# A change to a kernel

A Trainium2 kernel in raw Bass. Each change is traced through the code before it is run; then its result is given, and at the end why.

## The inputs

From the reference program:

~~~python
kernel_name = 'mk_decoder_preln_d2_seqx_r4_84fe50'
~~~

The reference program's inputs, by name, type and shape:

~~~text
x: float32 [8, 256, 512]
ctx_512: float32 [8, 256, 128]
L0_attn_Wq: float32 [512, 512]
L0_attn_bq: float32 [512]
L0_attn_Wk: float32 [512, 512]
L0_attn_bk: float32 [512]
L0_attn_Wv: float32 [512, 512]
L0_attn_bv: float32 [512]
L0_attn_Wo: float32 [512, 512]
L0_attn_bo: float32 [512]
L0_ffn_w_gate: float32 [2048, 512]
L0_ffn_w_up: float32 [2048, 512]
L0_ffn_w_down: float32 [512, 2048]
L1_attn_Wx: float32 [512, 288]
L1_attn_Wg: float32 [512, 512]
L1_attn_bg: float32 [512]
L1_attn_Wo: float32 [512, 512]
L1_attn_A: float32 [32, 128]
L1_attn_Dp: float32 [32]
L1_xattn_Wq: float32 [512, 512]
L1_xattn_Wkv_expand: float32 [1024, 128]
L1_xattn_Wout: float32 [512, 512]
L1_ffn_W: float32 [512, 512]
L1_ffn_gate_w: float32 [8, 512]
L1_ffn_A: float32 [8, 16, 512]
L1_ffn_B: float32 [8, 512, 16]
~~~

## The kernel

This version passes the check below. Parts that the changes do not touch are left out, as marked.

~~~python
from contextlib import ExitStack
import concourse.bass as bass
from concourse import mybir
F32 = mybir.dt.float32
BF16 = mybir.dt.bfloat16
F16 = mybir.dt.float16
FP8 = mybir.dt.float8e4
I32 = mybir.dt.int32
ALU = mybir.AluOpType
ACT = mybir.ActivationFunctionType
AX = mybir.AxisListType
P = 128
EPS = 1e-5
MASKED = -1e30
# ... lines 15 to 20 stand in the diff
        self.engine, self.sem, self.n = engine, sem, 0
    def __call__(self, instruction):
# ... lines 23 to 25 left out
    def wait(self, mark=None):
        self.engine.wait_ge(self.sem, self.n if mark is None else mark)
class Banks:
    def __init__(self, engine):
        self.engine, self.reader = engine, {}
# ... lines 31 to 34 left out
    def read_by(self, b, sem, value):
        self.reader[b] = (sem, value)
# ... lines 37 to 39 left out
class Split:
    def __init__(self, high, low):
        self.high, self.low = high, low
    def view(self, f):
        return Split(f(self.high), f(self.low))
def product_terms(stationary, moving):
    return ((stationary.high, moving.high), (stationary.high, moving.low), (stationary.low, moving.high))
def build(nc, x, ctx_rows, ctx_cols, A, F, M, G, Xd, out):
    B, S, D = x.shape
    DC = D // P
    TT = S // P
    L = ctx_cols.shape[1]
    PAIRS = B // 2
    H1, HD1 = 16, 32
    H2, HD2, KV2 = 32, 16, 8
    I = F["gate"].shape[0]
    FB = I // 512
    FC = I // P
    NH, N = M["Wx_delta"].shape[1] // 2, P
# ... lines 59 to 61 left out
    top = ExitStack()
    with top:
        def sb(stack, name, shape, dt=F32):
            return stack.enter_context(nc.sbuf_tensor(name, shape, dt))
        numbers = []
        def sem(name, stack=top):
            semaphore = stack.enter_context(nc.semaphore(name))
            numbers.append(semaphore.num)
            return semaphore
# ... lines 71 to 79 left out
        bank = [top.enter_context(nc.psum_tensor(f"bank{i}", [P, 512], F32)) for i in range(8)]
        bank16 = [b[:, :].bitcast(BF16) for b in bank]
        bankh = [b[:, :].bitcast(F16) for b in bank]
        def product(out, pairs, start=True, stop=True):
            terms = [t for pair in pairs for t in product_terms(*pair)]
            for i, (a_, b_) in enumerate(terms):
                last = nc.tensor.matmul(out, a_, b_, start=(start and i == 0), stop=(stop and i == len(terms) - 1))
            return last
        def split_weight(stack, name, shape):
            return Split(sb(stack, name + "_h", shape, F16), sb(stack, name + "_l", shape, F16))
        ident = sb(top, "ident", [P, P])
        ident16 = sb(top, "ident16", [P, P], BF16)
# ... lines 92 to 98 stand in the diff
        XN = [sb(top, f"XN{s}", [P, TT, D]) for s in range(2)]
        XT = [Split(sb(top, f"XH{s}", [P, DC, S], F16), sb(top, f"XL{s}", [P, DC, S], F16))
              for s in range(2)]
        stats = sb(top, "stats", [P, TT, 6])
        mv = [sb(top, f"mv{s}", [P, TT, 2]) for s in range(2)]
        var = [sb(top, f"var{s}", [P, TT]) for s in range(2)]
        rstd = [sb(top, f"rstd{s}", [P, TT]) for s in range(2)]
        QKS = [sb(top, f"QKS{s}", [P, 4 * DC * S], F16) for s in range(2)]
        QK = [Split(*(QKS[s][:, i * 2 * DC * S:(i + 1) * 2 * DC * S].rearrange("p (c a k) -> p c a k", c=DC, a=2)
# ... lines 108 to 115 stand in the diff
        done_dve, done_act, done_pool = sem("done_dve"), sem("done_act"), sem("done_pool")
        setup = sem("setup")
        with nc.Block() as block:
            @block.gpsimd
            def _(pool):
                own = Own(pool, done_pool)
                own(nc.gpsimd.memset(ident[:], 0.0))
                own(nc.gpsimd.memset(ident16[:], 0.0))
                own(nc.gpsimd.memset(identh[:], 0.0))
                own(nc.gpsimd.memset(hide_qk[:], 0.0))
# ... lines 126 to 135 stand in the diff
                for m in (ident, ident16, identh):
                    own(nc.gpsimd.affine_select(out=m[:], in_=m[:], compare_op=ALU.not_equal, fill=1.0, base=0,
                                                pattern=[[-1, P]], channel_multiplier=1))
                own(nc.gpsimd.affine_select(out=hide_qk[:], in_=hide_qk[:], compare_op=ALU.is_ge, fill=MASKED,
# ... lines 140 to 150 stand in the diff
                self.rstd_ready = sem(f"{name}_rstd_ready", st)
                self.xn_ready = sem(f"{name}_xn_ready", st)
                self.xt_ps = sem(f"{name}_xt_ps", st)
                self.xh_ready = sem(f"{name}_xh_ready", st)
                self.xt_ready = sem(f"{name}_xt_ready", st)
        def dve_norm(dve, own, n, s):
            for t in range(TT):
                own(nc.vector.bn_stats(stats[:, t, :], X[s][:, t, :]))
            own.wait()
            for t in range(TT):
                own(nc.vector.bn_aggr(mv[s][:, t, :], stats[:, t, :]))
            own.wait()
            nc.vector.tensor_scalar_add(var[s][:], mv[s][:, :, 1], EPS).then_inc(n.var_ready, 1)
            dve.wait_ge(n.rstd_ready, s + 1)
            for t in range(TT):
                nc.vector.tensor_scalar(XN[s][:, t, :], X[s][:, t, :], mv[s][:, t, 0:1], rstd[s][:, t:t + 1],
                                        ALU.subtract, ALU.mult).then_inc(n.xn_ready, 1)
        def pool_norm(pool, n, s):
            pool.wait_ge(n.var_ready, s + 1)
            nc.gpsimd.tensor_tensor(rstd[s][:], var[s][:], minus_half[:], ALU.pow).then_inc(n.rstd_ready, 1)
# ... lines 171 to 184 left out
        def dve_transposed(dve, s, xh_ready, xt_ready):
            for t in range(TT):
                dve.wait_ge(xh_ready, TT * s + t + 1)
                cols = slice(t * P, (t + 1) * P)
# ... lines 189 to 198 stand in the diff
                self.v_ps = sem(f"{name}_v_ps", st)
                self.vh_ready = sem(f"{name}_vh_ready", st)
# ... lines 201 to 209 stand in the diff
                self.pl_ready = sem(f"{name}_pl_ready", st)
                self.pv_done = sem(f"{name}_pv_done", st)
                self.o_ready = sem(f"{name}_o_ready", st)
                self.ot_ps = sem(f"{name}_ot_ps", st)
                self.oh_ready = sem(f"{name}_oh_ready", st)
                self.ot_ready = sem(f"{name}_ot_ready", st)
                self.y_ps = sem(f"{name}_y_ps", st)
                self.bias_done = sem(f"{name}_bias_done", st)
                self.x_done = sem(f"{name}_x_done", st)
            UNITS = 12
            def pe_front(self, pe, banks, s):
# ... lines 221 to 234 left out
                for t in range(TT):
# ... lines 236 to 240 left out
                    product(bank[t][:, :], [(src(k).view(lambda t_: t_[:, cols]), self.wv.view(lambda t_: t_[:, k, :]))
                                            for k in range(steps)], start=(self.bv is None)).then_inc(self.v_ps, 1)
                    banks.read_by(t, self.v_ready, TT * s + t + 1)
                pe.wait_ge(self.qk_ready, DC * s + DC)
                for u in range(self.UNITS):
                    b, j = 2 + u % 2, u % 4
                    rows = slice(32 * j, 32 * j + 32)
# ... lines 248 to 254 left out
                    else:
# ... lines 256 to 259 left out
                        last = nc.tensor.matmul(
                            bank[b][:, :].rearrange("p (c k) -> p c k", c=2)[:, :, P:S], ident16[:],
                            broadcast(hide_qk[:, :], 1, 2), start=False, stop=True)
                    last.then_inc(self.s_ps, 1)
                    banks.read_by(b, self.s_max, self.UNITS * s + u + 1)
            LAG = 3
# ... lines 266 to 291 stand in the diff
                    banks.read_by(b, self.p_ready, n + 1)
                def values(n):
                    s, h = n // H1, n % H1
# ... lines 295 to 306 left out
                def project(s):
                    for t in range(TT):
                        pe.wait_ge(self.ot_ready, TT * s + t + 1)
                        banks.take(2 + t)
                        cols = slice(t * P, (t + 1) * P)
                        product(bank[2 + t][:, :], [(XT[s].view(lambda t_: t_[:, c, cols]),
# ... lines 313 to 321 stand in the diff
                    if n == self.TURN:
                        pe_transpose(pe, banks, 0, XN, self.o_ready, lambda t: DC, self.ot_ps, self.ot_ready)
                    if n == self.TURN + 3:
                        project(0)
                for n in range(2 * H1 - self.LAG, 2 * H1):
# ... lines 327 to 329 left out
            def act_front(self, act, s):
                n = self.n
                act_transposed(act, s, n.xt_ps, n.xh_ready)
                for c in range(DC):
# ... lines 334 to 338 left out
                    else:
                        nc.scalar.activation(QK[s].high[:, c, 0, :], bank[b][:, 0:S], ACT.Identity,
                                             bias=self.bq[:, c:c + 1])
                        nc.scalar.activation(QK[s].high[:, c, 1, :], bank[b][:, S:2 * S], ACT.Identity,
                                             bias=self.bk[:, c:c + 1]).then_inc(self.qh_ready, 1)
                for t in range(TT):
                    act.wait_ge(self.v_ps, TT * s + t + 1)
# ... lines 346 to 356 stand in the diff
                    nc.scalar.activation(PR[n % 4][:, 0:S + P], bank[4 + n % 2][:, 0:S + P], ACT.Exp,
                                         scale=HD1 ** -0.5).then_inc(self.p_ready, 1)
# ... lines 359 to 361 left out
            def dve_front(self, dve, own, s):
                dve_norm(dve, own, self.n, s)
                dve_transposed(dve, s, self.n.xh_ready, self.n.xt_ready)
                for c in range(DC):
                    b = 6 + c % 2
                    dve.wait_ge(self.qh_ready, DC * s + c + 1)
                    if self.bq is None:
                        nc.vector.tensor_tensor(QK[s].low[:, c, :, :],
                                                bank[b][:, :].rearrange("p (a k) -> p a k", a=2),
                                                QK[s].high[:, c, :, :], ALU.subtract).then_inc(self.qk_ready, 1)
                    else:
                        nc.vector.scalar_tensor_tensor(QK[s].low[:, c, 0, :], bank[b][:, 0:S], self.bq[:, c:c + 1],
                                                       QK[s].high[:, c, 0, :], ALU.add, ALU.subtract)
                        nc.vector.scalar_tensor_tensor(QK[s].low[:, c, 1, :], bank[b][:, S:2 * S],
                                                       self.bk[:, c:c + 1], QK[s].high[:, c, 1, :], ALU.add,
                                                       ALU.subtract).then_inc(self.qk_ready, 1)
                for t in range(TT):
                    dve.wait_ge(self.vh_ready, TT * s + t + 1)
                    nc.vector.tensor_tensor(V1[s][:, t, :, 1, 0:HD1], bank[t][:, :].rearrange("p (h d) -> p h d", h=H1),
                                            V1[s][:, t, :, 0, 0:HD1], ALU.subtract).then_inc(self.v_ready, 1)
                for u in range(self.UNITS):
                    b, j = 2 + u % 2, u % 4
                    dve.wait_ge(self.s_ps, self.UNITS * s + u + 1)
                    heads = NM[s][:, :, 0:H1].rearrange("p t (c j) -> p t c j", j=4)
                    if u < 4:
                        nc.vector.tensor_reduce(heads[:, 0, :, j], bank[b][:, :].rearrange("p (c k) -> p c k", c=DC),
                                                AX.X, ALU.max, negate=True).then_inc(self.s_max, 1)
                    else:
                        c = 2 * ((u - 4) // 4)
# ... lines 391 to 401 stand in the diff
                    dve.wait_ge(self.pv_done, 4 * C + 4)
                    o = bank[6 + C % 2][:, 0:TT * 4 * (HD1 + 1)].rearrange("p (t j d) -> p t j d", t=TT, j=4)
# ... lines 404 to 406 left out
                    own.wait()
                    nc.vector.tensor_tensor(
                        XN[s][:, :, c * P:(c + 1) * P].rearrange("p t (j d) -> p t j d", j=4), o[:, :, :, 0:HD1],
                        broadcast(RS[:, :, 0:4], 3, HD1), ALU.mult).then_inc(self.o_ready, 1)
                def residual(s):
                    if self.bo is not None:
                        dve.wait_ge(self.bias_done, s + 1)
                    for t in range(TT):
# ... lines 415 to 420 stand in the diff
                        dve.wait_ge(self.pv_done, n - 3)
                    cols = slice(0, S + P)
                    nc.vector.tensor_tensor(PX[n % 4].low[:, cols], PR[n % 4][:, cols], PX[n % 4].high[:, cols],
                                            ALU.subtract).then_inc(self.pl_ready, 1)
# ... lines 425 to 429 left out
                        residual(0)
                normalise(2 * DC - 1)
# ... lines 432 to 443 stand in the diff
                    if n >= 4:
                        pool.wait_ge(self.pv_done, n - 3)
                    nc.gpsimd.tensor_scalar(PX[n % 4].high[:, 0:S + P], PR[n % 4][:, 0:S + P], 1.0, 0.0, ALU.mult,
                                            ALU.add).then_inc(self.ph_ready, 1)
        class Loader:
            def __init__(self, st, name, items, stage):
                self.items = items
                self.stage = stage
                self.loaded = [sem(f"{name}_loaded{i}", st) for i in range(len(stage))]
                self.high_ready = sem(f"{name}_high", st)
                self.low_ready = sem(f"{name}_low", st)
            def staged(self, i):
                dst = self.items[i][0].high
# ... lines 457 to 462 left out
            def sp(self, sp):
                for i, (_, src) in enumerate(self.items):
                    n = len(self.stage)
                    if i >= n:
                        sp.wait_ge(self.low_ready, i - n + 1)
                    sp.dma_start(self.staged(i), src).then_inc(self.loaded[i % n], 16)
            def act(self, act):
                for i, (w, _) in enumerate(self.items):
                    n = len(self.stage)
                    act.wait_ge(self.loaded[i % n], 16 * (i // n + 1))
                    nc.scalar.copy(w.high, self.staged(i)).then_inc(self.high_ready, 1)
            def dve(self, dve):
                for i, (w, _) in enumerate(self.items):
                    dve.wait_ge(self.high_ready, i + 1)
                    nc.vector.tensor_tensor(w.low, self.staged(i), w.high, ALU.subtract).then_inc(self.low_ready, 1)
        def whole(w):
            return w.view(lambda t_: t_[:, :, :] if len(t_.shape) == 3 else t_[:, :])
        l0 = ExitStack()
        with l0:
            wq, wk, wv, wo = (split_weight(l0, f"l0_{n}", [P, DC, D]) for n in ("wq", "wk", "wv", "wo"))
            bq, bk = (sb(l0, f"l0_{n}", [P, DC]) for n in ("bq", "bk"))
            bv, bo = split_weight(l0, "l0_bv", [P, D]), sb(l0, "l0_bo", [P, D])
# ... lines 485 to 489 left out
            with quant:
# ... lines 491 to 512 left out
                with nc.Block() as block:
                    @block.sync
                    def _(sp):
                        loader.sp(sp)
                        for i, (src, _, _) in enumerate(units):
                            if i >= 2:
                                sp.wait_ge(raw_free, i - 1)
                            dst = raw[i % 2][:, :].rearrange("p (a k) -> p a k", a=src.shape[1])
                            sp.dma_start(dst, src).then_inc(raw_in[i % 2], 16)
                    @block.scalar
                    def _(act):
# ... lines 524 to 527 left out
                        for i, (_, name, g) in enumerate(units):
                            for half in range(2):
                                act.wait_ge(w_ps, 2 * i + half + 1)
                                src = bank16[(2 * i + half) % 4]
                                if name == "down":
                                    dst = down16[:, 8 * half:8 * half + 8, g * P:(g + 1) * P]
                                    src = src.rearrange("p (k n) -> p k n", k=8)
                                else:
                                    w = gate16 if name == "gate" else up16
                                    dst = w[:, 2 * half:2 * half + 2, g * 512:(g + 1) * 512]
# ... lines 538 to 559 left out
                    def _(dve):
                        own = Own(dve, done_dve)
                        loader.dve(dve)
                        for i in range(U):
# ... lines 564 to 568 left out
                            own.wait()
                            own(nc.vector.tensor_scalar(q_max[:], q_max[:], TINY, HUGE, ALU.max, ALU.min))
                            own.wait()
                            own(nc.vector.tensor_scalar(q_e[:].bitcast(I32), q_max[:].bitcast(I32), EXPONENT, None,
                                                        ALU.bitwise_and))
                            own.wait()
# ... lines 575 to 577 left out
                            own.wait()
                            nc.vector.tensor_tensor(blocks(qy), blocks(src), broadcast(q_inv[:], 2, BLOCK),
                                                    ALU.mult).then_inc(raw_free, 1)
# ... lines 581 to 583 left out
                            own.wait()
                            own(nc.vector.tensor_scalar(qc[:], qc[:], 1.0, ALIGN / 2, ALU.max, ALU.mult))
                            own.wait()
                            own(nc.vector.tensor_tensor(qy[:], qy[:], qc[:], ALU.add))
                            own.wait()
                            own(nc.vector.tensor_tensor(qy[:], qy[:], qc[:], ALU.subtract))
                            own.wait()
                            own(nc.vector.tensor_scalar(qy[:], qy[:], 6.0, -6.0, ALU.min, ALU.max))
                            own.wait()
                            if i >= 2:
                                dve.wait_ge(w_ps, 2 * (i - 1))
                            nc.vector.tensor_tensor(blocks(w16[i % 2]), blocks(qy), broadcast(q_sc[:], 2, BLOCK),
                                                    ALU.mult).then_inc(w16_ready, 1)
                            dve.wait_ge(w16_ready, i + 1)
                        own.wait()
                        dve.sem_clear(done_dve)
            clear(numbers[before:])
# ... lines 601 to 619 stand in the diff
                def _(pool):
                    for s in range(2):
                        nc.gpsimd.memset(V2[s][:], 0.0).then_inc(prep, 1)
                    nc.gpsimd.memset(low_rows[:], 0.0).then_inc(prep, 1)
                    pool.wait_ge(prep, 3)
                    for s in range(2):
                        nc.gpsimd.memset(V2[s][:, :, :, 0, HD2:HD2 + 1], 1.0).then_inc(prep, 1)
                    for i, r in enumerate((32, 96)):
# ... lines 628 to 635 stand in the diff
                x_in="SP: X", ctx_in="SP: KR", val_in="SP: V2", krh_ready="", ks_ready="", xs_ready="DVE: XS",
                qs_ps="PE: 8 of 32 transposed", qs_ready="ACT: they are in QS", vh_ready="", v_ready="", ph_ready="", pl_ready="", s_ps="PE: scores [query, key] of a pair of heads",
                s_max="DVE: their maxima", nm_ready="", nm_ps="", nmt_ready="", st_ps="", p_ready="", pv_done="",
                o_ready="DVE: a chunk of 8 heads normalised", x_done="Pool: X updated")
            c2s = {n: sem(f"xattn_{n}", l0) for n in names}
            fs = {n: sem(f"ffn_{n}", l0) for n in (
                "xq_ready", "xqt_ps", "xqt_ready", "gu_ps", "silu_ready", "in_done", "iq_ready", "iqt_ps",
                "iqt_ready", "down_ps", "x_done")}
            stored = sem("l0_stored", l0)
            loop_sems = numbers[first:]
            def quantise(dve, own, src, nb, dst):
# ... lines 647 to 650 left out
                own.wait()
                own(nc.vector.tensor_scalar(m, m, TINY, HUGE, ALU.max, ALU.min))
                own.wait()
                own(nc.vector.tensor_scalar(e.bitcast(I32), m.bitcast(I32), EXPONENT, None, ALU.bitwise_and))
                own.wait()
# ... lines 656 to 658 left out
                own.wait()
                own(nc.vector.tensor_tensor(blocks(Z8[:, 0:n]), blocks(src), broadcast(inv, 2, BLOCK), ALU.mult,
                                            saturate=False))
                own.wait()
                own(nc.vector.tensor_scalar(Z16[:, 0:n], Z8[:, 0:n], 7.5 / 64, -7.5 / 64, ALU.min, ALU.max))
                own.wait()
                return nc.vector.tensor_tensor(blocks(dst), blocks(Z16[:, 0:n]), broadcast(sc, 2, BLOCK), ALU.mult)
            with nc.Fori(0, PAIRS) as it:
                with nc.Block() as block:
                    @block.sync
                    def _(sp):
                        for s in range(2):
                            n = 2 * it + s
                            sp.dma_start(X[s][:, :, :], x[bass.ds(n, 1)].rearrange("a (t p) d -> p (a t) d", p=P)
                                         ).then_inc(c2s["x_in"], 16)
                            sp.wait_ge(c2s["x_in"], 16 * (s + 1))
                            for t in range(TT):
# ... lines 676 to 681 stand in the diff
                                sp.wait_ge(c2s["ks_ready"], s)
                            for u in range(P // HD2):
                                sp.dma_start(KR[HD2 * u:HD2 * (u + 1), :, :],
                                             ctx_cols[bass.ds(n, 1)].rearrange("a (g d) k -> (a d) g k", d=HD2)
                                             ).then_inc(c2s["ctx_in"], 16)
                        for s in range(2):
                            n = 2 * it + s
                            sp.wait_ge(fs["x_done"], TT * s + TT)
                            sp.dma_start(Xd[bass.ds(n, 1)].rearrange("a (t p) d -> p (a t) d", p=P), X[s][:, :, :]
                                         ).then_inc(stored, 16)
                        sp.wait_ge(stored, 32)
                    @block.tensor
                    def _(pe):
# ... lines 695 to 698 left out
                        def x_front(s):
# ... lines 700 to 712 left out
                            for u in range(32):
                                t, g, i, b = u // 16, (u % 16) // 2, u % 2, 2 + u % 2
                                rows = slice(64 * i, 64 * i + 64)
# ... lines 716 to 732 left out
                        def x_scores(n):
                            s, h, b = n // H2, n % H2, 4 + n % 2
                            g, pair, i = h // 4, h // 2, h % 2
                            rows = slice(64 * i, 64 * i + 64)
# ... lines 737 to 877 left out
                    def _(dve):
# ... lines 879 to 883 left out
                        for s in range(2):
# ... lines 885 to 896 left out
                            part = lambda t, i: XS[:, t, :, :].rearrange("p h (a r d) -> p h a r d", a=2, r=2)[
# ... lines 898 to 951 left out
                        def product(T):
                            for fb in range(FB):
                                g = T * FB + fb
                                dve.wait_ge(fs["silu_ready"], g + 1)
                                if fb == 0:
                                    own.wait()
                                nc.vector.tensor_tensor(IN[T % 2][:, fb * 512:(fb + 1) * 512], SG[g % 2][:, :],
                                                        bank[4 + g % 2][:, :], ALU.mult).then_inc(fs["in_done"], 1)
                            dve.wait_ge(fs["in_done"], (T + 1) * FB)
                            if T:
                                dve.wait_ge(fs["iqt_ps"], 2 * T)
                            else:
                                dve.wait_ge(fs["xqt_ps"], 2 * TT)
                                dve.wait_ge(fs["xq_ready"], 2)
                            quantise(dve, own, IN[T % 2][:, :], I // BLOCK, IQ[T % 2][:, :]
                                     ).then_inc(fs["iq_ready"], 1)
                            dve.wait_ge(fs["iq_ready"], T + 1)
# ... lines 969 to 978 left out
                        own.wait()
                        dve.sem_clear(done_dve)
                    @block.gpsimd
# ... lines 982 to 987 stand in the diff
                        def add_mixed(s):
# ... lines 989 to 1003 left out
        l1 = ExitStack()
        with l1:
# ... lines 1006 to 1012 left out
            xq_w = split_weight(l1, "xq_w", [P, DC, D])
            xkv_w = split_weight(l1, "xkv_w", [P, 2, D])
            xo_w = split_weight(l1, "xo_w", [P, DC, D])
# ... lines 1016 to 1021 left out
            BT = [split_weight(l1, f"BT{s}", [P, S]) for s in range(2)]
            CS = [sb(l1, f"CS{s}", [P, S]) for s in range(2)]
            db = [sb(l1, f"db{s}", [2 * NH, S], F16) for s in range(2)]
            pickh = sb(l1, "pickh", [2 * NH, NH, P], F16)
# ... lines 1026 to 1032 stand in the diff
            GT = [sb(l1, f"GT{s}", [P, TT, D]) for s in range(2)]
            LG = sb(l1, "LG", [P, TT, E])
            m1, m2 = sb(l1, "m1", [P, TT]), sb(l1, "m2", [P, TT])
            t1, t2, pick1, pick2, ex = (sb(l1, n, [P, TT, E]) for n in ("t1", "t2", "pick1", "pick2", "ex"))
# ... lines 1037 to 1042 left out
            with prep1:
# ... lines 1044 to 1050 left out
              with nc.Block() as block:
                @block.sync
                def _(sp):
                    loader.sp(sp)
                    sp.wait_ge(loader.low_ready, len(loader.items))
                @block.scalar
                def _(act):
                    pairs = [(A_T[:, :], M["A"]), (g_b[:, :], M["bg"].partition_broadcast(P)),
                             (d_p[:, :], M["Dp"].partition_broadcast(P))]
                    for dst, src in pairs:
                        act.dma_start(dst, src).then_inc(w1_in, 16)
# ... lines 1062 to 1064 left out
                def _(pool):
                    nc.gpsimd.memset(pickh[:], 0.0).then_inc(pickh_made, 1)
                    for fold in range(2):
                        pool.wait_ge(pickh_made, fold + 1)
                        nc.gpsimd.affine_select(out=pickh[:], in_=pickh[:], compare_op=ALU.not_equal, fill=1.0,
                                                base=-NH * fold, pattern=[[-1, NH], [0, P]],
                                                channel_multiplier=1).then_inc(pickh_made, 1)
                @block.vector
                def _(dve):
# ... lines 1074 to 1077 left out
                    for i in range(2):
                        nc.vector.memset(DA[i][:, :, 0:1], 0.0).then_inc(done_dve, 1)
# ... lines 1080 to 1083 left out
            x_in, ctx_in = sem("l1_x_in", l1), sem("l1_ctx_in", l1)
            nm_ = Norm(l1, "ssm")
            ms = {n: sem(f"ssm_{n}", l1) for n in (
                "bc_ps", "bc_ready", "b_low_ready", "db_ps", "dbh_ready", "db_ready", "gate_ps", "gate_z", "gate_ready",
                "z_ps", "w_ready", "e_ready", "l_ready", "delta_ready", "da_ready", "dd_ready", "hs_ready",
# ... lines 1089 to 1096 stand in the diff
            stored = sem("l1_stored", l1)
            loop_sems = numbers[first:]
            with nc.Fori(0, PAIRS) as it:
                with nc.Block() as block:
                    @block.sync
                    def _(sp):
                        for s in range(2):
                            n = 2 * it + s
                            sp.dma_start(X[s][:, :, :], Xd[bass.ds(n, 1)].rearrange("a (t p) d -> p (a t) d", p=P)
                                         ).then_inc(x_in, 16)
                            sp.wait_ge(x_in, 16 * (s + 1))
                            if s:
# ... lines 1109 to 1114 stand in the diff
                            sp.dma_start(out[bass.ds(n, 1)].rearrange("a (t p) d -> p (a t) d", p=P), X[s][:, :, :]
                                         ).then_inc(stored, 16)
                        sp.wait_ge(stored, 32)
# ... lines 1118 to 1284 left out
                    def _(dve):
# ... lines 1286 to 1419 left out
                        own.wait()
                        dve.sem_clear(done_dve)
                    @block.gpsimd
                    def _(pool):
                        for s in range(2):
                            pool_norm(pool, nm_, s)
                        for s in range(2):
                            pool.wait_ge(nm_.xt_ps, TT * s + TT)
                            nc.gpsimd.tensor_tensor(
# ... lines 1429 to 1431 left out
                                ALU.mult).then_inc(ms["skip_ready"], 1)
                        def square(G):
                            pool.wait_ge(ms["delta_ready"], G + 1)
                            if G >= 2:
                                pool.wait_ge(ms["hs_ready"], G - 1)
                            nc.gpsimd.tensor_tensor(DD[G % 2][:, :, :], Zs[G % 3][:, :, :], Zs[G % 3][:, :, :],
                                                    ALU.mult).then_inc(ms["dd_ready"], 1)
                        def times_c(G):
                            heads = HS[G % 2][:, HG // 2:HG, :]
                            pool.wait_ge(ms["hs_ready"], G + 1)
# ... lines 1442 to 1444 left out
                        for G in range(2 * NG):
                            if G >= 1:
                                times_c(G - 1)
                            if G + 1 < 2 * NG:
                                square(G + 1)
# ... lines 1450 to 1455 stand in the diff
                clear(loop_sems)
def kernel(**inputs):
# ... lines 1458 to 1467 left out
    B, S, D = w["x"].shape
# ... lines 1469 to 1474 left out
    F = {n: dram(f"f_{n}", w[f"L0_ffn_w_{n}"]) for n in ("gate", "up", "down")}
# ... lines 1476 to 1489 left out
~~~

## The check

Each version is built for the chip and then run in the instruction-level simulator with its race detector on. The run must end, and the outputs must be finite and agree with the reference within bounds. A version can fail by a data race, a semaphore race, a deadlock, NaN or inf, wrong values, a read of memory that it has not written, or a refusal by the build. The simulator fills memory that was never written with NaN and refuses most reads of bytes that still belong to an earlier tile.

## Change 1, to the kernel above

~~~diff
--- before.py
+++ after.py
@@ -15,6 +15,7 @@
 EXPONENT = 0x7F800000
 BLOCK = 32
 TINY, HUGE = 2.0 ** -100, 2.0 ** 120
+RANGE = 256.0
 ALIGN = 1.5 * 2.0 ** 23
 class Own:
     def __init__(self, engine, sem):
@@ -92,7 +93,6 @@
         identh = sb(top, "identh", [P, P], F16)
         hide_qk = sb(top, "hide_qk", [P, P], BF16)
         hide_kq = sb(top, "hide_kq", [P, P], BF16)
-        pick = sb(top, "pick", [P, 32, P], BF16)
         minus_half = sb(top, "minus_half", [P, TT])
         ones = sb(top, "ones", [P, 1])
         X = [sb(top, f"X{s}", [P, TT, D]) for s in range(2)]
@@ -108,8 +108,8 @@
                       for i in range(2))) for s in range(2)]
         V1 = [sb(top, f"V1{s}", [P, TT, H1, 2, HD1 + 1], F16) for s in range(2)]
         NM = [sb(top, f"NM{s}", [P, TT, 32]) for s in range(2)]
-        NMH = [sb(top, f"NMH{s}", [P, TT, 4, 32], BF16) for s in range(2)]
-        NMT = [sb(top, f"NMT{s}", [P, S], BF16) for s in range(2)]
+        NQ = [Split(sb(top, f"NQH{s}", [32, S], F16), sb(top, f"NQL{s}", [32, S], F16))
+              for s in range(2)]
         PR = [sb(top, f"PR{i}", [P, 512]) for i in range(4)]
         PX = [Split(sb(top, f"PH{i}", [P, 512], F16), sb(top, f"PL{i}", [P, 512], F16)) for i in range(4)]
         RS = sb(top, "RS", [P, TT, 8])
@@ -126,10 +126,9 @@
                 own(nc.gpsimd.memset(hide_kq[:], 0.0))
                 own(nc.gpsimd.memset(minus_half[:], -0.5))
                 own(nc.gpsimd.memset(ones[:], 1.0))
-                own(nc.gpsimd.memset(pick[:], 0.0))
                 for s in range(2):
                     own(nc.gpsimd.memset(V1[s][:], 0.0))
-                    own(nc.gpsimd.memset(NMH[s][:], 0.0))
+                    own(nc.gpsimd.memset(NM[s][:], 0.0))
                 own.wait()
                 for s in range(2):
                     own(nc.gpsimd.memset(V1[s][:, :, :, 0, HD1:HD1 + 1], 1.0))
@@ -140,11 +139,7 @@
                                             base=0, pattern=[[-1, P]], channel_multiplier=1))
                 own(nc.gpsimd.affine_select(out=hide_kq[:], in_=hide_kq[:], compare_op=ALU.is_ge, fill=MASKED,
                                             base=0, pattern=[[1, P]], channel_multiplier=-1))
-                for third in range(4):
-                    own(nc.gpsimd.affine_select(out=pick[:], in_=pick[:], compare_op=ALU.not_equal, fill=1.0,
-                                                base=-32 * third, pattern=[[-1, 32], [0, P]],
-                                                channel_multiplier=1))
-                    own.wait()
+                own.wait()
         class Norm:
             def __init__(self, st, name):
                 self.var_ready = sem(f"{name}_var_ready", st)
@@ -189,10 +184,15 @@
                 nc.vector.tensor_tensor(XT[s].low[:, :, cols], bank[t][:, :].rearrange("p (c k) -> p c k", c=DC),
                                         XT[s].high[:, :, cols], ALU.subtract).then_inc(xt_ready, 1)
         class Causal:
-            def __init__(self, st, name, wq, wk, wv, wo, bq=None, bk=None, bv=None, bo=None, cross=False):
+            def __init__(self, st, name, stack, wq, wk, wv, wo, bq=None, bk=None, bv=None, bo=None, cross=False,
+                         free=None):
                 self.n = Norm(st, name)
                 self.wq, self.wk, self.wv, self.wo = wq, wk, wv, wo
                 self.bq, self.bk, self.bv, self.bo, self.cross = bq, bk, bv, bo, cross
+                self.stack, self.free = stack, free
+                self.stack_in = sem(f"{name}_stack_in", st)
+                self.max_in = sem(f"{name}_max_in", st)
+                self.rest_ready = sem(f"{name}_rest_ready", st)
                 self.qk_ps = sem(f"{name}_qk_ps", st)
                 self.qh_ready = sem(f"{name}_qh_ready", st)
                 self.qk_ready = sem(f"{name}_qk_ready", st)
@@ -201,9 +201,9 @@
                 self.v_ready = sem(f"{name}_v_ready", st)
                 self.s_ps = sem(f"{name}_s_ps", st)
                 self.s_max = sem(f"{name}_s_max", st)
-                self.nm_ready = sem(f"{name}_nm_ready", st)
                 self.nm_ps = sem(f"{name}_nm_ps", st)
-                self.nmt_ready = sem(f"{name}_nmt_ready", st)
+                self.nqh_ready = sem(f"{name}_nqh_ready", st)
+                self.nq_ready = sem(f"{name}_nq_ready", st)
                 self.st_ps = sem(f"{name}_st_ps", st)
                 self.p_ready = sem(f"{name}_p_ready", st)
                 self.ph_ready = sem(f"{name}_ph_ready", st)
@@ -266,26 +266,23 @@
             TURN = H1 + 5
             def pe_back(self, pe, banks):
                 def maxima(s):
-                    pe.wait_ge(self.nm_ready, s + 1)
+                    pe.wait_ge(self.s_max, self.UNITS * (s + 1))
                     banks.take(s)
                     for t in range(TT):
-                        last = nc.tensor.transpose(bank16[s][:, t * P:(t + 1) * P],
-                                                   NMH[s][:, t, :, :].rearrange("p a h -> p (a h)"), ident16[:])
+                        last = nc.tensor.transpose(bank[s][0:32, t * P:(t + 1) * P], NM[s][:, t, :], ident[:])
                     last.then_inc(self.nm_ps, 1)
-                    banks.read_by(s, self.nmt_ready, s + 1)
-                    pe.wait_ge(self.nmt_ready, s + 1)
-                    pe.wait_ge(self.v_ready, TT * s + TT)
+                    banks.read_by(s, self.nq_ready, s + 1)
                 def scores(n):
                     s, h, b = n // H1, n % H1, 4 + n % 2
-                    c, j = h // 4, h % 4
-                    rows = slice(32 * j, 32 * j + 32)
+                    if h == 0:
+                        pe.wait_ge(self.stack_in, 16 * 24 * (s + 1))
+                        pe.wait_ge(self.max_in, 16 * 2 * (s + 1))
+                        pe.wait_ge(self.rest_ready, 2 * s + 2)
+                        pe.wait_ge(self.v_ready, TT * s + TT)
                     banks.take(b)
-                    q, k = (QK[s].view(lambda t_: t_[rows, c, i, :]) for i in range(2))
-                    product(bank[b][:, 0:S], [(k.view(lambda t_: t_[:, 0:P]), q)], stop=False)
-                    product(bank[b][:, S:S + P], [(k.view(lambda t_: t_[:, P:S]), q.view(lambda t_: t_[:, P:S]))],
-                            start=False, stop=False)
-                    nc.tensor.matmul(bank[b][:, 0:S], pick[:, h, :], NMT[s][:, :], start=False, stop=False)
-                    nc.tensor.matmul(bank[b][:, S:S + P], pick[:, h, :], NMT[s][:, P:S], start=False, stop=False)
+                    q, k = self.stack[s][:, 0, h, :], self.stack[s][:, 1, h, :]
+                    nc.tensor.matmul(bank[b][:, 0:S], k[:, 0:P], q, start=True, stop=False)
+                    nc.tensor.matmul(bank[b][:, S:S + P], k[:, P:S], q[:, P:S], start=False, stop=False)
                     diagonal = bank[b][:, :].rearrange("p (a k) -> p a k", a=2)[:, :, 0:P]
                     nc.tensor.matmul(diagonal, ident16[:], broadcast(hide_kq[:, :], 1, 2), start=False,
                                      stop=True).then_inc(self.st_ps, 1)
@@ -313,9 +310,9 @@
                                                      self.wo.view(lambda t_: t_[:, c, :])) for c in range(DC)]
                                 ).then_inc(self.y_ps, 1)
                         banks.read_by(2 + t, self.x_done, TT * s + t + 1)
+                for s in range(2):
+                    maxima(s)
                 for n in range(2 * H1):
-                    if n % H1 == 0:
-                        maxima(n // H1)
                     scores(n)
                     if n >= self.LAG:
                         values(n - self.LAG)
@@ -346,11 +343,10 @@
                     nc.scalar.copy(V1[s][:, t, :, 0, 0:HD1], bank[t][:, :].rearrange("p (h d) -> p h d", h=H1)
                                    ).then_inc(self.vh_ready, 1)
             def act_back(self, act):
+                for s in range(2):
+                    act.wait_ge(self.nm_ps, s + 1)
+                    nc.scalar.mul(NQ[s].high[:, :], bank[s][0:32, 0:S], 1 / RANGE).then_inc(self.nqh_ready, 1)
                 for n in range(2 * H1):
-                    s, h = n // H1, n % H1
-                    if h == 0:
-                        act.wait_ge(self.nm_ps, s + 1)
-                        nc.scalar.copy(NMT[s][:, :], bank16[s][:, 0:S]).then_inc(self.nmt_ready, 1)
                     act.wait_ge(self.st_ps, n + 1)
                     if n >= 4:
                         act.wait_ge(self.pl_ready, n - 3)
@@ -391,11 +387,6 @@
                         nc.vector.tensor_reduce(heads[:, 1, c:c + 2, j],
                                                 bank[b][:, :].rearrange("p (c k) -> p c k", c=2),
                                                 AX.X, ALU.max, negate=True).then_inc(self.s_max, 1)
-                dve.wait_ge(self.s_max, self.UNITS * s + self.UNITS)
-                own(nc.vector.tensor_copy(NMH[s][:, :, 0, 0:H1], NM[s][:, :, 0:H1]))
-                own.wait()
-                nc.vector.tensor_tensor(NMH[s][:, :, 1, 0:H1], NM[s][:, :, 0:H1], NMH[s][:, :, 0, 0:H1],
-                                        ALU.subtract).then_inc(self.nm_ready, 1)
             def dve_back(self, dve, own):
                 def normalise(C):
                     s, c = C // DC, C % DC
@@ -415,6 +406,10 @@
                         dve.wait_ge(self.y_ps, TT * s + t + 1)
                         nc.vector.tensor_tensor(X[s][:, t, :], X[s][:, t, :], bank[2 + t][:, :],
                                                 ALU.add).then_inc(self.x_done, 1)
+                for s in range(2):
+                    dve.wait_ge(self.nqh_ready, s + 1)
+                    nc.vector.scalar_tensor_tensor(NQ[s].low[:, :], bank[s][0:32, 0:S], 1 / RANGE, NQ[s].high[:, :],
+                                                   ALU.mult, ALU.subtract).then_inc(self.nq_ready, 1)
                 for n in range(2 * H1):
                     dve.wait_ge(self.ph_ready, n + 1)
                     if n >= 4:
@@ -432,12 +427,37 @@
                 dve_transposed(dve, 1, self.oh_ready, self.ot_ready)
                 residual(1)
                 dve.wait_ge(self.x_done, 2 * TT)
+            def sp_stack(self, sp, s):
+                sp.wait_ge(self.qk_ready, DC * s + DC)
+                if self.free is not None:
+                    sp.wait_ge(*self.free)
+                high, low = (part[:, :, :, :].rearrange("p c a k -> p a c k") for part in (QK[s].high, QK[s].low))
+                for j in range(4):
+                    rows = slice(32 * j, 32 * j + 32)
+                    dst = self.stack[s].rearrange("p a (c j) k -> p a c j k", j=4)[:, :, :, j, :]
+                    for slot, q, k in ((0, high, high), (1, low, high), (2, high, low)):
+                        to = slice(32 * slot, 32 * slot + 32)
+                        sp.dma_start(dst[to, 0], q[rows, 0]).then_inc(self.stack_in, 16)
+                        sp.dma_start(dst[to, 1], k[rows, 1]).then_inc(self.stack_in, 16)
+            def sp_maxima(self, sp, s):
+                sp.wait_ge(self.nq_ready, s + 1)
+                sp.wait_ge(self.rest_ready, 2 * s + 1)
+                for i, part in enumerate((NQ[s].high, NQ[s].low)):
+                    sp.dma_start(self.stack[s][96 + i:97 + i, 0, :, :], part[0:H1, :]).then_inc(self.max_in, 16)
             def pool_part(self, pool, s):
                 pool_norm(pool, self.n, s)
                 if self.bo is not None:
                     pool.wait_ge(self.n.xn_ready, TT * s + TT)
                     nc.gpsimd.tensor_tensor(X[s][:, :, :], X[s][:, :, :], broadcast(self.bo[:, :], 1, TT),
                                             ALU.add).then_inc(self.bias_done, 1)
+            def pool_stack(self, pool):
+                pool.wait_ge(*((self.bias_done, 2) if self.bo is not None else (self.n.rstd_ready, 2)))
+                if self.free is not None:
+                    pool.wait_ge(*self.free)
+                for s in range(2):
+                    for i, value in enumerate((0.0, RANGE)):
+                        nc.gpsimd.memset(self.stack[s][96:P, i, :, :], value).then_inc(self.rest_ready, 1)
+                        pool.wait_ge(self.rest_ready, 2 * s + i + 1)
             def pool_back(self, pool):
                 for n in range(2 * H1):
                     pool.wait_ge(self.p_ready, n + 1)
@@ -601,19 +621,24 @@
             work = sb(l0, "work", [P, 4096])
             XS = work[:, 0:2048].bitcast(F16).rearrange("p (t h r) -> p t h r", t=TT, h=H2)
             QS = [QKS[s][:, :].rearrange("p (h k) -> p h k", k=S) for s in range(2)]
-            KR = work[:, 2048:4096].rearrange("p (g k) -> p g k", g=KV2)
-            KRH = sb(l0, "KRH", [P, KV2, S], F16)
+            stack0 = sb(l0, "stack0", [P, 4096])
+            stacks = [w_[:, :].bitcast(F16).rearrange("p (a h k) -> p a h k", a=2, h=H1) for w_ in (stack0, work)]
+            KR = stack0[:, 0:2048].rearrange("p (g k) -> p g k", g=KV2)
+            KRH = stack0[:, 2048:3072].bitcast(F16).rearrange("p (g k) -> p g k", g=KV2)
             KS = [sb(l0, f"KS{s}", [P, KV2, S], F16) for s in range(2)]
             low_rows = sb(l0, "low_rows", [P, 1])
             VR = [sb(l0, f"VR{s}", [P, TT, KV2, HD2]) for s in range(2)]
             V2 = [sb(l0, f"V2{s}", [P, TT, KV2, 2, HD2 + 1], F16) for s in range(2)]
-            SG = [sb(l0, f"SG{i}", [P, 512]) for i in range(2)]
+            SG = [stack0[:, 3072 + 512 * i:3584 + 512 * i] for i in range(2)]
             IN = [work[:, 0:I]] * 2
             IQ = [work[:, I:I + I // 2].bitcast(BF16)] * 2
             IQT = [work[:, I + I // 2:2 * I].bitcast(BF16).rearrange("p (f n) -> p f n", f=FC)] * 2
-            Z8 = sb(l0, "Z8", [P, I], FP8)
-            Z16 = sb(l0, "Z16", [P, I], BF16)
+            Z8 = stack0[:, 0:I // 4].bitcast(FP8)
+            Z16 = stack0[:, 512:512 + I // 2].bitcast(BF16)
             a_max, a_e, a_inv, a_sc = (sb(l0, n, [P, I // BLOCK]) for n in ("a_max", "a_e", "a_inv", "a_sc"))
+            pick = sb(l0, "pick", [P, 32, P], BF16)
+            NMH = [sb(l0, f"NMH{s}", [P, TT, 4, 32], BF16) for s in range(2)]
+            NMT = [sb(l0, f"NMT{s}", [P, S], BF16) for s in range(2)]
             prep = sem("prep", l0)
             with nc.Block() as block:
                 @block.gpsimd
@@ -628,8 +653,17 @@
                         pool.wait_ge(prep, 5 + i)
                         nc.gpsimd.memset(low_rows[r:r + 32, :], -1.0).then_inc(prep, 1)
                     pool.wait_ge(prep, 7)
+                    nc.gpsimd.memset(pick[:], 0.0).then_inc(prep, 1)
+                    for s in range(2):
+                        nc.gpsimd.memset(NMH[s][:], 0.0).then_inc(prep, 1)
+                    pool.wait_ge(prep, 10)
+                    for i in range(4):
+                        nc.gpsimd.affine_select(out=pick[:], in_=pick[:], compare_op=ALU.not_equal, fill=1.0,
+                                                base=-32 * i, pattern=[[-1, 32], [0, P]],
+                                                channel_multiplier=1).then_inc(prep, 1)
+                        pool.wait_ge(prep, 11 + i)
             first = len(numbers)
-            a = Causal(l0, "attn", wq, wk, wv, wo, bq, bk, bv, bo)
+            a = Causal(l0, "attn", stacks, wq, wk, wv, wo, bq, bk, bv, bo)
             c2 = Norm(l0, "xattn")
             nf = Norm(l0, "ffn")
             names = dict(
@@ -676,6 +710,11 @@
                                 sp.dma_start(VR[s][:, t, :, :],
                                              ctx_rows[bass.ds(n, 1), t * P:(t + 1) * P, :].rearrange(
                                                  "a p (g d) -> (a p) g d", g=KV2)).then_inc(c2s["val_in"], 16)
+                        for s in range(2):
+                            a.sp_stack(sp, s)
+                        for s in range(2):
+                            a.sp_maxima(sp, s)
+                        sp.wait_ge(a.st_ps, H1)
                         for s in range(2):
                             n = 2 * it + s
                             if s:
@@ -982,6 +1021,7 @@
                     def _(pool):
                         for s in range(2):
                             a.pool_part(pool, s)
+                        a.pool_stack(pool)
                         a.pool_back(pool)
                         for s in range(2):
                             pool_norm(pool, c2, s)
@@ -1026,7 +1066,7 @@
             HG, NG = 4, NH // 4
             chunks = sb(l1, "chunks", [P, 10, HG, S])
             Zs, Ws = [chunks[:, i] for i in range(3)], [chunks[:, 3 + i] for i in range(3)]
-            DA, DD = [chunks[:, 6 + i] for i in range(2)], [chunks[:, 8 + i] for i in range(2)]
+            DD, DA = [chunks[:, 6 + i] for i in range(2)], [chunks[:, 8 + i] for i in range(2)]
             staging = [chunks[:, i:i + 2].rearrange("p a h t -> p (a h t)") for i in range(0, 10, 2)]
             HS = [sb(l1, f"HS{i}", [P, HG, S]) for i in range(2)]
             CR = HS[0][:, 0, :]
@@ -1089,8 +1129,10 @@
                 "hc_ready", "hc_pool_ready", "y_mm", "skip_ready", "sum_ready", "mix_ready", "mh_ready", "mt_ps",
                 "mt_ready", "y_ps", "x_done")}
             ch_ready, ct_ready = sem("l1_ch_ready", l1), sem("l1_ct_ready", l1)
-            c = Causal(l1, "cross", xq_w, xkv_w.view(lambda t_: t_[:, 0:1, :]), xkv_w.view(lambda t_: t_[:, 1:2, :]),
-                       xo_w, cross=True)
+            stacks = [chunks[:, 4 * i:4 * i + 4].rearrange("p a h t -> p (a h t)").bitcast(F16).rearrange(
+                "p (a h k) -> p a h k", a=2, h=H1) for i in range(2)]
+            c = Causal(l1, "cross", stacks, xq_w, xkv_w.view(lambda t_: t_[:, 0:1, :]), xkv_w.view(lambda t_: t_[:, 1:2, :]),
+                       xo_w, cross=True, free=(ms["hs_ready"], 2 * NG))
             nl = Norm(l1, "lora")
             ls = {n: sem(f"lora_{n}", l1) for n in (
                 "ag_ps", "lg_ready", "ex_shift", "ex_ready", "hw_ready", "hwt_ps", "hwh_ready", "hwt_ready", "y_ps", "x_done")}
@@ -1109,6 +1151,10 @@
                                 sp.wait_ge(ct_ready, s)
                             sp.dma_start(CR, ctx_cols[bass.ds(n, 1)].rearrange("a d k -> (a d) k")
                                          ).then_inc(ctx_in, 16)
+                        for s in range(2):
+                            c.sp_stack(sp, s)
+                        for s in range(2):
+                            c.sp_maxima(sp, s)
                         for s in range(2):
                             n = 2 * it + s
                             sp.wait_ge(ls["x_done"], TT * s + TT)
@@ -1450,6 +1496,7 @@
                         times_c(2 * NG - 1)
                         for s in range(2):
                             c.pool_part(pool, s)
+                        c.pool_stack(pool)
                         c.pool_back(pool)
                         for s in range(2):
                             pool_norm(pool, nl, s)
~~~

### Trace

1. The hunks, in order.
- `RANGE = 256.0` is added.
- `pick` leaves the top stack, as do `NMH` and `NMT`. `NQ[s]` arrives, [32, S] F16 high and low.
- Setup: Pool zeroes `NM[s]` instead of `NMH`, and the `pick` build goes.
- `Causal` gains `stack`, `free`, `stack_in`, `max_in` and `rest_ready`. `nm_ready`/`nmt_ready` become `nqh_ready`/`nq_ready`.
- `pe_back`: fp32 transposes of `NM` go into banks 0 and 1, both `maxima` run first, and `scores` uses two 128-row matmuls on the stack plus the mask.
- `act_back`/`dve_back` form `NQ.high` and `NQ.low`. The end of `dve_front` loses the `NMH` split.
- New `sp_stack`, `sp_maxima` and `pool_stack`.
- Layer 0: `stack0` is new; `KR`, `KRH`, `SG`, `Z8` and `Z16` alias it; `work` is the second stack; `pick`, `NMH` and `NMT` are rebuilt there under `prep`.
- Layer 0 SP and Pool calls are added, with an SP wait on `a.st_ps`.
- Layer 1: `DA`/`DD` swap chunks, the stacks alias chunks 0 to 7, `free=(hs_ready, 2*NG)`, and SP and Pool calls are added.

2. Arithmetic of the stacked product. Slots are (qh,kh), (ql,kh), (qh,kl) on rows 0-31, 32-63 and 64-95, the same three terms as `product_terms`. Rows 96-127 hold q = 0 and k = 256. Rows 96 and 97 of q then receive `NQ.high` and `NQ.low`, which together are NM/256, so the product adds NM. Rows 98-127 add 0·256. For head h = 4c+j, `"p a (c j) k -> p a c j k"` with `[:, :, :, j, :]` selects the destination and rows 32j the source. The values agree.

3. Are the maxima read before they are complete? PE waits `s_max` at 12(s+1): 12 for s=0 and 24 for s=1. DVE makes those increments, one per unit. Columns 16-31 of `NM` are zeroed in setup, so nothing unwritten is transposed. The output is 32 partitions × 256 fp32, inside one bank. It closes.

4. Banks 0 and 1. `banks.take(s)` follows the recorded reader `v_ready`. ACT reads after `nm_ps`, and DVE reads after `nqh_ready`, so the two never overlap on the bank. `read_by(s, self.nq_ready, s + 1)` covers both, since `nq_ready` follows `nqh_ready`. The `scalar_tensor_tensor` has one PSUM input and one SBUF input, which the Trainium skill's PSUM page permits.

5. PSUM flags in `scores`. The first matmul has `start=True` and clears the bank. The second writes columns 256-383 with bits clear, so it overwrites. The mask then adds. This is sound.

6. `rest_ready` by hand. Pool memsets (s=0,i=0), waits 1, (0,1) waits 2, (1,0) waits 3, (1,1) waits 4. SP waits 2s+1, that is 1 and 3, just after the zeroing of the q rows it overwrites. PE waits 2s+2. One instruction is in flight at a time, so each wait has one meaning.

7. `stack_in` by hand. `sp_stack` issues 4 j × 3 slots × 2 = 24 DMAs, each `.then_inc(self.stack_in, 16)`. For s=0 they reach 384, and for s=1 768. PE waits `16 * 24 * (s + 1)`: 384 at n=0, 768 at n=16. Are the s=1 DMAs held until the s=0 ones land? SP runs
`for s in range(2): a.sp_stack(sp, s)`, and inside, the only waits are `qk_ready` at DC·s+DC and `free`. Neither mentions `stack_in`. So 48 DMAs may be in flight on one semaphore.

8. Does something downstream order them? The PE reaches `scores(0)` only after `maxima(1)`, which needs `s_max` at 24. Those units run after `qk_ready` reached 2·DC, which is just what releases the second `sp_stack`. So the s=1 DMAs are already allowed to be issued when PE waits for 384, and some of their increments can count toward it. The Trainium skill's DMA page says exactly this: with two DMAs in flight on one semaphore, a wait can pass before the earlier has fully landed, because the later one's early engine completions fill the count. It also says completion is not FIFO per issuing engine, so SP's issue order does not help. The suspicion stands.

9. Could `max_in` cover it indirectly? `sp_maxima(0)` is issued after all 48 stack DMAs, on the same queue, without waiting for them; but PE meets its wait for 384 on `stack_in` before its wait on `max_in`. `max_in` has the same defect: two DMAs for s=0 and two for s=1, with PE waiting 32. SP issues s=1's pair after `nq_ready` 2 and `rest_ready` 3, neither of which follows the first pair's completion. Both waits can be met by different increments. The unchanged code avoids this for X, with `sp.wait_ge(c2s["x_in"], 16 * (s + 1))` between its loads, and `Loader` uses one semaphore per slot.

10. Aliases in layer 0. `KR` covers columns 0-2047 of `stack0`. Its load follows `sp.wait_ge(a.st_ps, H1)`, and the 16th mask matmul ends the reads of stack 0. `KRH` is 2048-3071, and `SG` 3072-4095. With `IN`, `IQ` and `IQT` filling `work` to 2I = 4096, I is 2048, so `Z8` takes 0-511 and `Z16` 512-1535. These come in the ffn, after the cross part that uses `KR`. `work` is reused as `XS` after the residual of both sequences, which needs all scores. No fault shows, though many users' lines are left out.

11. Layer 1. One stack is 4·4·256 = 4096 fp32, or 8192 F16 = 2·16·256. SP and Pool both wait `hs_ready` at 2·NG before touching chunks 0-7. Whether every reader of `Zs` and `Ws` is finished then lies in lines left out.

12. Deadlock and build. SP waits `qk_ready`, then `nq_ready`, then `st_ps` 16. None needs a later SP load within the same attention, so no cycle is seen. The per-layer SBUF growth for layer 0 is roughly 16 KiB for `stack0`, less 14 KiB for the four moved buffers, plus 2 KiB for `NQ`; the total cannot be formed. The maxima DMA has destination [1, 16, 256] and source [16, 256], equal in element count. Whether the builder demands equal rank is not shown, so a refusal stays possible but unsupported.

13. Weighing. The certain defect is the shared DMA semaphore: `stack_in` at 384, met first by PE at n=0, then `max_in` at 32. The missing order exists on every schedule. If it let a read through early it would also be a data race, but the wait itself is what the detector should flag first. The forecast is a semaphore race, with a refusal or an undetected pass as the remainder.

Verdict before the run: it fails with a semaphore race (chance of passing: 10 in 100).

### Result

The version failed with a semaphore race.

~~~text
SemaphoreRace: PE (I-1346) waits for semaphore $122 attn_stack_in >= 384, which can be met by SP (I-860) (incremented it to 16), SP (I-861) (incremented it to 32), SP (I-862) (incremented it to 48), SP (I-863) (incremented it to 64), SP (I-864) (incremented it to 80), SP (I-865) (incremented it to 96), SP (I-866) (incremented it to 112), SP (I-867) (incremented it to 128), SP (I-868) (incremented it to 144), SP (I-869) (incremented it to 160), SP (I-870) (incremented it to 176), SP (I-871) (incremented it to 192), SP (I-872) (incremented it to 208), SP (I-873) (incremented it to 224), SP (I-874) (incremented it to 240), SP (I-875) (incremented it to 256), SP (I-876) (incremented it to 272), SP (I-877) (incremented it to 288), SP (I-878) (incremented it to 304), SP (I-879) (incremented it to 320), SP (I-880) (incremented it to 336), SP (I-881) (incremented it to 352), SP (I-882) (incremen
~~~

## Trying a fix

Steps 7 and 8 found it: the message's attn_stack_in >= 384 is the PE wait before scores(0), and SP's second group of 24 DMAs is unordered with it; the printed list is cut at I-882. Step 9's max_in at 32 has the same slip and is mended too.

~~~diff
--- before.py
+++ after.py
@@ -440,4 +440,5 @@
                         sp.dma_start(dst[to, 0], q[rows, 0]).then_inc(self.stack_in, 16)
                         sp.dma_start(dst[to, 1], k[rows, 1]).then_inc(self.stack_in, 16)
+                sp.wait_ge(self.stack_in, 16 * 24 * (s + 1))
             def sp_maxima(self, sp, s):
                 sp.wait_ge(self.nq_ready, s + 1)
@@ -445,4 +446,5 @@
                 for i, part in enumerate((NQ[s].high, NQ[s].low)):
                     sp.dma_start(self.stack[s][96 + i:97 + i, 0, :, :], part[0:H1, :]).then_inc(self.max_in, 16)
+                sp.wait_ge(self.max_in, 16 * 2 * (s + 1))
             def pool_part(self, pool, s):
                 pool_norm(pool, self.n, s)
~~~

SP now issues the second sequence's copies only after 384, and its second pair of maxima copies only after 32, so the later increments follow the counted ones. No SBUF or semaphore is added. The new waits need only DMAs already issued, so no cycle should form. The remaining risk is a second fault hidden so far, chiefly in the layer 1 aliases of Zs and Ws, whose readers are left out. Chance of passing: 77 in 100.

The patched version passed the check.

The run confirms that these two waits together remove the race in the simulator; the patched version was not run on a chip. The patch cures the fault: the second sequence's increments come after the counts that PE waits for. It gives up the overlap of the two sequences' stack copies and of their maxima copies. The waits for `s` = 1 are more than the fault needs. The `max_in` line was not tested alone.

## Why change 1 failed

The Trainium skill's DMA page decides the case: a wait on a semaphore that DMAs in flight share can pass before the earlier data has landed, and completion is not FIFO per issuing engine. Before the change no DMA stood here: `scores` read `QK[s]` and `NMT[s]` directly, behind `qk_ready` and `nmt_ready`. A chip could read stale rows of `stack[0]`; this was not run, and how often it would happen is not known.

The trace in hindsight. The forecast was right. Step 7 found the shared count and step 8 decided it. One detail of step 1 is false: of the three moved buffers, `pick` and `NMH` are filled under `prep`, while `NMT` is merely allocated in layer 0. Nothing in the forecast rested on it.

Step 9's second fault, `max_in`, is real by the same argument, though no run reported it. The patched version waits for 32 between the two pairs of DMAs.

The pass settles, for the check, step 12's doubts over a deadlock and over the [1, 16, 256] destination, and step 11's unseen readers of `Zs` and `Ws`. The operands of that DMA and the left-out lines stand unchanged in the patched version, where two SP waits are the whole difference. Steps 10 and 11 rested partly on left-out lines.

To carry over. When two batches of DMAs count on one semaphore and a wait is meant for the first batch alone, check that the second batch is ordered after the first batch's full count or after that wait, or give each batch its own semaphore. Issue order alone, even from one queue, does not make a count name its batch.
